# A change to a kernel

A Trainium2 kernel in Tile. Each change is traced through the code before it is run; then its result is given, and at the end why.

## The inputs

From the reference program:

~~~python
kernel_name = 'mk_recurrent_d2_jaxref_r8_d990b6'
~~~

The reference program's inputs, by name, type and shape:

~~~text
L0_attn_x: float32 [8, 1024, 128]
L0_attn_time_mix_k: float32 [1, 1, 128]
L0_attn_time_mix_v: float32 [1, 1, 128]
L0_attn_time_mix_r: float32 [1, 1, 128]
L0_attn_time_decay: float32 [16, 8]
L0_attn_time_first: float32 [16, 8]
L0_attn_Wk: float32 [128, 128]
L0_attn_Wv: float32 [128, 128]
L0_attn_Wr: float32 [128, 128]
L0_attn_Wo: float32 [128, 128]
L0_attn_ln_g: float32 [128]
L0_attn_ln_b: float32 [128]
L0_ffn_w_gate: float32 [352, 128]
L0_ffn_w_up: float32 [352, 128]
L0_ffn_w_down: float32 [128, 352]
L1_attn_Wq: float32 [1024, 128]
L1_attn_Wk: float32 [1024, 128]
L1_attn_Wv: float32 [1024, 128]
L1_attn_wq_conv: float32 [1024, 1, 4]
L1_attn_wk_conv: float32 [1024, 1, 4]
L1_attn_wv_conv: float32 [1024, 1, 4]
L1_attn_Wfa: float32 [128, 128]
L1_attn_Wfb: float32 [1024, 128]
L1_attn_Wb: float32 [8, 128]
L1_attn_Wga: float32 [128, 128]
L1_attn_Wgb: float32 [1024, 128]
L1_attn_A_log: float32 [8]
L1_attn_dt_bias: float32 [8, 128]
L1_attn_o_norm_w: float32 [128]
L1_attn_Wo: float32 [128, 1024]
L1_ffn_W1: float32 [4, 128, 512]
L1_ffn_b1: float32 [4, 512]
L1_ffn_W2: float32 [4, 512, 128]
L1_ffn_b2: float32 [4, 128]
L1_ffn_Wg: float32 [128, 4]
L1_ffn_bg: float32 [4]
~~~

## The kernel

This version passes the check below. Parts that the changes do not touch are left out, as marked.

~~~python
from contextlib import ExitStack
import concourse.bass as bass
import concourse.tile as tile
from concourse import mybir
from concourse._compat import with_exitstack
F32 = mybir.dt.float32
I32 = mybir.dt.int32
AF = mybir.ActivationFunctionType
ALU = mybir.AluOpType
AX = mybir.AxisListType
PSUM = bass.MemoryType.PSUM
DRAM = bass.MemoryType.DRAM
P = 128
NBP = 4
NC4 = 4
H = 8
LN_EPS = 1e-5
FI = 352
FCH = ((0, 128), (128, 128), (256, 96))
class K:
    def __init__(self, tc):
        self.tc = tc
        self.nc = tc.nc
    def t(self, pool, shape, tag, dt=F32):
        return pool.tile(shape, dt, name=tag, tag=tag)
def make_ident(nc, ident):
    nc.gpsimd.memset(ident, 0.0)
    nc.gpsimd.affine_select(out=ident, in_=ident, pattern=[[-1, P]], compare_op=ALU.not_equal,
                            fill=1.0, base=0, channel_multiplier=1)
def rsqrt(k, pool, v, n, tag):
    nc = k.nc
    y = k.t(pool, [P, n], tag + "_y")
    t = k.t(pool, [P, n], tag + "_nt")
    nc.vector.tensor_scalar(out=y.bitcast(I32), in0=v.bitcast(I32), scalar1=1, scalar2=None, op0=ALU.logical_shift_right)
    nc.vector.tensor_scalar(out=y.bitcast(I32), in0=y.bitcast(I32), scalar1=-1, scalar2=0x5F3759DF, op0=ALU.mult, op1=ALU.add)
    for _ in range(3):
        nc.gpsimd.tensor_tensor(out=t, in0=y, in1=y, op=ALU.mult)
        nc.gpsimd.tensor_tensor(out=t, in0=t, in1=v, op=ALU.mult)
        nc.gpsimd.tensor_scalar(out=t, in0=t, scalar1=-0.5, scalar2=1.5, op0=ALU.mult, op1=ALU.add)
        nc.gpsimd.tensor_tensor(out=y, in0=y, in1=t, op=ALU.mult)
    return y
# ... lines 42 to 60 left out
def load_weights(k, I, cst, c0, tmp, ps):
# ... lines 62 to 65 left out
    def w(name, shape, src=None, eng=None, pool=None):
        a = k.t(pool or cst, shape, name)
        (eng or nc.sync).dma_start(out=a, in_=src if src is not None else I[name])
        return a
# ... lines 70 to 78 left out
    dexp = k.t(c0, [P, 1], "dexp")
    nc.scalar.activation(out=dexp, in_=td, func=AF.Exp)
    nc.vector.tensor_copy(k.decay, dexp.to_broadcast([P, 256]))
    k.tf = w("tf", [P, 1], pool=c0)
# ... lines 83 to 110 left out
    for i, (o, n) in enumerate(FCH):
        pt = k.t(ps, [P, 512], "g")
        nc.tensor.transpose(pt[:n, :P], r[:, o:o + n], k.ident)
        nc.scalar.copy(k.wdq[:n, i, :], pt[:n, :P])
    k.cw = w("conv", [P, 2, H, 4])
    k.wfa = w("wfaT", [P, P])
    k.wfb = w("wfbT", [P, 1024])
# ... lines 118 to 120 left out
    k.negA = k.t(cst, [P, H], "negA")
    nc.scalar.activation(out=k.negA, in_=al, func=AF.Exp)
    nc.vector.tensor_scalar(out=k.negA, in0=k.negA, scalar1=-1.0, scalar2=None, op0=ALU.mult)
    k.dt = w("dt", [P, H])
# ... lines 125 to 129 left out
def value_weights(k, I, D, pool):
    nc = k.nc
    for i in range(4):
        wv = k.t(pool, [P, 256], "wv0")
        nc.sync.dma_start(out=wv, in_=I["wqkvT"][:, 2, 256 * i:256 * i + 256])
        cv = k.t(pool, [P, 4, 256], "cv0")
        nc.sync.dma_start(out=cv, in_=I["convv"][:, :, 256 * i:256 * i + 256].to_broadcast([P, 4, 256]))
        nc.vector.tensor_tensor(out=cv, in0=cv, in1=wv.unsqueeze(1).to_broadcast([P, 4, 256]), op=ALU.mult)
        nc.sync.dma_start(out=D["wv"][i], in_=cv)
def layer0(k, I, D, ctx):
    tc, nc = k.tc, k.nc
    wk = ctx.enter_context(tc.tile_pool(name="p1", bufs=2))
    st1 = ctx.enter_context(tc.tile_pool(name="p1s", bufs=2))
    ps = ctx.enter_context(tc.tile_pool(name="ps1", bufs=8, space=PSUM))
# ... lines 144 to 147 left out
    G = lambda: k.t(ps, [P, 512], "g")
    for bp in range(NBP):
        prev = None
        for c in range(NC4):
# ... lines 152 to 167 left out
            for i in range(3):
# ... lines 169 to 171 left out
                nc.tensor.matmul(q3, lhsT=k.w0b[:, i, :], rhs=xnT[:, :, 0:256], start=False, stop=True)
                pr.append(q)
            kk = k.t(wk, [P, 512], "k0")
            nc.scalar.copy(kk, pr[0])
# ... lines 176 to 188 left out
            for j in range(4):
                nc.tensor.transpose(po[:, P * j:P * j + P], o[:, P * j:P * j + P], k.ident)
            mv = stats(k, st1, [po[:, P * j:P * j + P] for j in range(4)], "lno")
            vo = k.t(st1, [P, 4], "vo")
            nc.vector.tensor_scalar(out=vo, in0=mv[:, :, 1], scalar1=LN_EPS, scalar2=None, op0=ALU.add)
# ... lines 194 to 208 left out
            for j in range(4):
                pg, pu = G(), G()
                nc.tensor.matmul(pg[:, :FI], lhsT=xqT[:, P * j:P * j + P], rhs=k.wgq[:, 0, :], start=True, stop=True)
                nc.tensor.matmul(pu[:, :FI], lhsT=xqT[:, P * j:P * j + P], rhs=k.wgq[:, 1, :], start=True, stop=True)
                nc.scalar.activation(out=h[:, j, :], in_=pg[:, :FI], func=AF.Silu)
                nc.vector.tensor_tensor(out=h[:, j, :], in0=h[:, j, :], in1=pu[:, :FI], op=ALU.mult)
            hv = h.rearrange("p j f -> p (j f)")
# ... lines 216 to 228 left out
            gg = k.t(wk, [P, 512], "g0")
            nc.scalar.activation(out=gg, in_=pd, func=AF.Silu)
            sv = s.rearrange("p j c -> p (j c)")
            nc.vector.tensor_mul(gg, gg, sv)
# ... lines 233 to 242 left out
            nc.sync.dma_start(out=D["xTp"][:, 2 * bp:2 * bp + 2, 3 + 256 * c:3 + 256 * c + 256], in_=xp)
def stats(k, pool, srcs, tag):
    nc = k.nc
    n = len(srcs)
    st = k.t(pool, [P, n, 6], tag + "_st")
    mv = k.t(pool, [P, n, 2], tag + "_mv")
    for j, s in enumerate(srcs):
        nc.vector.bn_stats(out=st[:, j, :], in_=s)
        nc.vector.bn_aggr(out=mv[:, j, :], in_=st[:, j, :])
    return mv
def layernorm(k, pool, wk, x, tag):
    nc = k.nc
    mv = stats(k, pool, [x[:, j, :] for j in range(4)], tag)
    v = k.t(pool, [P, 4], tag + "_v")
    nc.vector.tensor_scalar(out=v, in0=mv[:, :, 1], scalar1=LN_EPS, scalar2=None, op0=ALU.add)
    rs = rsqrt(k, pool, v, 4, tag)
    xn = k.t(wk, [P, 4, P], tag + "_xn")
    for j in range(4):
        nc.vector.tensor_scalar(out=xn[:, j, :], in0=x[:, j, :], scalar1=mv[:, j, 0:1], scalar2=rs[:, j:j + 1],
                                op0=ALU.subtract, op1=ALU.mult)
    return xn
def view(a, off, dims):
    return bass.AP(tensor=a.tensor, offset=a.offset + off, ap=[a.ap[0], *dims])
class Attn:
    def __init__(self, k, I, D, out, ctx):
        self.k, self.I, self.D, self.out = k, I, D, out
        tc, nc = k.tc, k.nc
        E = ctx.enter_context
        pool = lambda name, bufs, **kw: E(tc.tile_pool(name=name, bufs=bufs, **kw))
        self.sb = pool("sb", 1)
        self.pj = pool("pj", 1, space=PSUM)
        self.lv = pool("lv", 1, space=PSUM)
        self.ep = pool("ep", 1, space=PSUM)
        self.gp = pool("gp", 2, space=PSUM)
        self.st = pool("st", 2, space=PSUM)
        self.dr = pool("dr2", 2, space=DRAM)
        self.S = [self.t([P, H, P], "S%d" % b) for b in range(2)]
        self.vf = [self.t([P, 8, P], "vf%d" % i) for i in range(2)]
        self.af = [self.t([P, 8, P], "af%d" % i) for i in range(2)]
        self.vt = self.t([P, 8, 64], "vt")
        self.vb = self.t([P, 1024], "vb")
        self.U = self.t([P, 1024], "U")
        for a in self.vf + self.af + [self.vt, self.vb, self.U]:
            nc.gpsimd.memset(a, 0.0)
        nc.gpsimd.memset(self.vb[:, 0:1024:33], 1.0)
        self.nv = 0
        self.last = None
    def t(self, shape, tag, bufs=1):
        return self.sb.tile(shape, F32, name=tag, tag=tag, bufs=bufs)
    def G(self):
        return self.k.t(self.gp, [P, 512], "g")
    def E(self):
        return self.k.t(self.ep, [P, 512], "e")
    def Q(self):
        return self.k.t(self.st, [P, 512], "q")
    def tab(self, inst):
        if self.last is not None:
            self.k.tc.add_manual_dep(inst.ins, self.last.name,
                                     mybir.DependencyInfo(mybir.DependencyClass.NoSync, mybir.DependencyReason.DATA),
                                     reason="table order")
        self.last = inst.ins
    def run(self, batches):
        todo = [(n, i) for n in range(len(batches)) for i in range(4)]
        Bs = {}
        def batch(n):
            if n not in Bs:
                Bs[n] = self.prep(batches[n])
            return Bs[n]
        ahead = 5
        def do(f, p):
            if 0 <= p < len(todo):
                f(batch(todo[p][0]), todo[p][1])
        for p in range(-ahead - 2, len(todo)):
            do(self.gates, p)
            do(self.state, p)
            do(self.decays, p + ahead + 1)
            do(self.softplus, p + ahead + 2)
            do(self.levels, p + ahead)
            if p % 4 != 3:
                do(self.merge, p + 1)
            do(self.expert, p)
            do(self.output, p)
            if p % 4 == 3:
                do(self.merge, p + 1)
            do(self.keys, p + ahead + 1)
            do(self.values, p + 1)
    def prep(self, g):
        k, nc = self.k, self.k.nc
        bp, c = g // 4, g % 4
        B = {"g": g}
        xp = B["xp"] = self.t([P, 2, 260], "xp", 3)
        nc.sync.dma_start(out=xp, in_=self.D["xTp"][:, 2 * bp:2 * bp + 2, 256 * c:256 * c + 260])
        fa = B["fa"] = self.t([P, 512], "fa")
        pf = self.E()
        nc.tensor.matmul(pf.rearrange("p (b t) -> p b t", b=2), lhsT=k.wfa, rhs=xp[:, :, 4:260], start=True, stop=True)
        nc.scalar.copy(fa, pf)
        pb = self.E()
        for j in range(4):
            nc.tensor.matmul(pb[:, 8 * j:8 * j + 8], lhsT=self.tok(xp, j), rhs=k.wb, start=True, stop=True)
        be = B["beta"] = self.t([P, 4, H], "beta", 3)
        bv = be.rearrange("p j h -> p (j h)")
        self.tab(nc.scalar.activation(out=bv, in_=pb[:, :32], func=AF.Sigmoid))
        B["ssk"] = self.t([P, H, 4], "ssk", 3)
        B["ssq"] = self.t([P, H, 4], "ssq", 3)
        dt = lambda shape, tag: self.k.t(self.dr, shape, tag)
        B["dM"] = dt([4, 8, 4, 32, 162], "dM")
        B["dB"] = dt([4, P, 8, 96], "dB")
        B["dK"] = dt([4, P, 8, P], "dK")
        B["pairs"] = [{} for _ in range(4)]
        return B
    @staticmethod
    def tok(xp, j, shift=0):
        o = 3 - shift + P * (j % 2)
        return xp[:, j // 2, o:o + P]
    def keys(self, B, i):
        k, nc = self.k, self.k.nc
        V = nc.vector
        r = B["pairs"][i]
        F = r["F"] = self.t([P, 2, 2, 512], "F", 6)
        wd = r["wd"] = self.t([P, 2, 8], "wd", 3)
        w2 = self.t([P, 2, 256], "wqk")
        nc.sync.dma_start(out=w2, in_=self.I["wqkvT"][:, 0:2, 256 * i:256 * i + 256])
        for hl in range(2):
            h = 2 * i + hl
            for n in range(2):
                q = 1 - n
                pp = k.t(self.pj, [P, 2, 512], "pj")
                for b in range(2):
                    nc.tensor.matmul(pp[:, b, :259], lhsT=w2[:, q, P * hl:P * hl + P], rhs=B["xp"][:, b, 0:259], start=True, stop=True)
                yt = self.t([P, 512], "y", 3)
                y = yt.rearrange("p (b t) -> p b t", b=2)
                w = k.cw[:, q, h, :]
                nc.scalar.activation(out=y, in_=pp[:, :, 3:259], func=AF.Copy, scale=w[:, 3:4])
                for j in range(3):
                    V.scalar_tensor_tensor(out=y, in0=pp[:, :, j:j + 256], scalar=w[:, j:j + 1], in1=y, op0=ALU.mult, op1=ALU.add)
                self.tab(nc.scalar.activation(out=F[:, n, hl, :], in_=yt, func=AF.Silu))
        for hl in range(2):
            h = 2 * i + hl
            pp = k.t(self.pj, [P, 2, 512], "pj")
            pk, pq = pp[:, 0, :], pp[:, 1, :]
            for j in range(4):
                cs = slice(P * j, P * j + P)
                nc.tensor.transpose(pk[:, cs], F[:, 0, hl, cs], k.ident)
                nc.tensor.transpose(pq[:, cs], F[:, 1, hl, cs], k.ident)
            kn = self.t([P, 512], "y", 3)
            nc.scalar.copy(kn, pk)
            jk = self.t([P, P], "junk")
            jd = self.t([P, P], "junkd")
            for j in range(4):
                cs = slice(P * j, P * j + P)
                nc.scalar.activation(out=jk, in_=pk[:, cs], func=AF.Square, accum_out=B["ssk"][:, h, j:j + 1])
                nc.scalar.activation(out=jk, in_=pq[:, cs], func=AF.Square, accum_out=B["ssq"][:, h, j:j + 1])
                V.scalar_tensor_tensor(out=jd, in0=pq[:, cs], scalar=1.0, in1=kn[:, cs], op0=ALU.mult,
                                       op1=ALU.mult, accum_out=wd[:, 1, 4 * hl + j:4 * hl + j + 1])
        v = self.t([P, 8], "kv_v", 2)
        V.tensor_scalar(out=v, in0=B["ssk"][:, 2 * i:2 * i + 2, :].rearrange("p h j -> p (h j)"), scalar1=128e-6,
                        scalar2=None, op0=ALU.add)
        rv = self.t([P, 8], "kv_r", 2)
        V.reciprocal(rv, v)
        V.tensor_tensor(out=wd[:, 0].rearrange("p (h j) -> p h j", h=2), in0=rv.rearrange("p (h j) -> p h j", h=2),
                        in1=B["beta"][:, :, 2 * i:2 * i + 2].rearrange("p j h -> p h j"), op=ALU.mult)
        y = rsqrt(k, self.sb, v, 8, "kv")
        ik = r["ik"] = self.t([P, 8], "ik", 8)
        nc.gpsimd.tensor_tensor(out=ik, in0=y, in1=v, op=ALU.mult)
    def softplus(self, B, i):
        k, nc = self.k, self.k.nc
        V = nc.vector
        r = B["pairs"][i]
        RR = r["sp"] = self.t([P, 1024], "R")
        EE = self.t([P, 1024], "E")
        for hl in range(2):
            h = 2 * i + hl
            cs = slice(512 * hl, 512 * hl + 512)
            pz = self.E()
            nc.tensor.matmul(pz, lhsT=k.wfb[:, P * h:P * h + P], rhs=B["fa"], start=True, stop=True)
            dt = k.dt[:, h:h + 1]
            nc.scalar.activation(out=EE[:, cs], in_=pz, func=AF.Abs, bias=dt)
            nc.scalar.activation(out=RR[:, cs], in_=pz, func=AF.Relu, bias=dt)
        self.tab(nc.scalar.activation(out=EE, in_=EE, func=AF.Exp, scale=-1.0))
        for hl in range(2):
            cs = slice(512 * hl, 512 * hl + 512)
            L = self.t([P, 512], "L")
            self.tab(nc.scalar.activation(out=L, in_=EE[:, cs], func=AF.Ln, bias=1.0))
            V.tensor_add(RR[:, cs], RR[:, cs], L)
            L = self.t([P, 512], "L")
            V.tensor_scalar(out=L, in0=EE[:, cs], scalar1=1.0, scalar2=-1.0, op0=ALU.add, op1=ALU.add)
            V.tensor_sub(EE[:, cs], EE[:, cs], L)
        V.tensor_add(RR, RR, EE)
    def decays(self, B, i):
        k, nc = self.k, self.k.nc
        r = B["pairs"][i]
        a = r["a"] = self.t([P, 1024], "a", 2)
        for hl in range(2):
            h = 2 * i + hl
            cs = slice(512 * hl, 512 * hl + 512)
            self.tab(nc.scalar.activation(out=a[:, cs], in_=r["sp"][:, cs], func=AF.Exp, scale=k.negA[:, h:h + 1]))
    def levels(self, B, i):
        k, nc = self.k, self.k.nc
        V = nc.vector
        r = B["pairs"][i]
        F, tot = r["F"], r["a"]
        M = self.t([P, 8, 162], "M")
        nc.scalar.copy(M[:, :, 80:162:81], r["wd"].rearrange("p q u -> p u q"))
        KB = self.t([P, 1024], "KB")
        A = self.t([P, 8, 96], "A")
        V.tensor_tensor(out=KB, in0=F[:, 0].rearrange("p h t -> p (h t)"), in1=tot, op=ALU.mult)
        Fm = F.rearrange("p i h t -> p i (h t)")
        for l in range(7):
            hh = 1 << l
            if l % 2 == 0:
                la = k.t(self.lv, [P, 512], "lv")
            for u in range(8):
                o = la[:, 256 * (l % 2) + 32 * u:256 * (l % 2) + 32 * u + 32]
                if l < 5:
                    for qd in range(4):
                        cs = slice(P * u + 32 * qd, P * u + 32 * qd + 32)
                        rh = Fm[:, :, cs].rearrange("p i (n s t) -> p i n s t", s=2, t=hh)[:, :, :, 1, :]
                        nc.tensor.matmul(o[32 * qd:32 * qd + 32].rearrange("p (i n t) -> p i n t", i=2, t=hh),
                                         lhsT=KB[:, cs], rhs=rh, start=True, stop=True, tile_position=(0, 32 * qd))
                else:
                    if l == 6:
                        o = la[:, 64 * u:64 * u + 64]
                    for b in range(0, P, 2 * hh):
                        L = slice(P * u + b, P * u + b + hh)
                        R = slice(P * u + b + hh, P * u + b + 2 * hh)
                        nc.tensor.matmul(o[b:b + hh], lhsT=KB[:, L], rhs=Fm[:, 1, R], start=True, stop=True,
                                         tile_position=(0, b))
                        nc.tensor.matmul(o[b + hh:b + 2 * hh], lhsT=Fm[:, 0, R], rhs=KB[:, L], start=True, stop=True,
                                         tile_position=(0, b + hh))
            nb = 512 // hh
            tl, tr = tot[:, 0:2 * nb:2], tot[:, 1:2 * nb:2]
            Fr = Fm.rearrange("p i (n s t) -> p i n s t", s=2, t=hh)[:, :, :, 1, :]
            V.tensor_tensor(out=Fr, in0=Fr, in1=view(tl, 0, [[0, 2], [2, nb], [0, hh]]), op=ALU.mult)
            Kl = KB.rearrange("p (n s t) -> p n s t", s=2, t=hh)[:, :, 0, :]
            V.tensor_tensor(out=Kl, in0=Kl, in1=tr.unsqueeze(2).to_broadcast([P, nb, hh]), op=ALU.mult)
            nt = self.t([P, nb], "tot%d" % l, 8 if l == 6 else 1)
            V.tensor_tensor(out=nt, in0=tl, in1=tr, op=ALU.mult)
            tot = nt
            if l % 2 == 1:
                lv = la.rearrange("p (l u i e) -> p i l u e", l=2, u=8, i=2)
                for q in range(2):
                    o = 81 * q + 16 * (l - 1)
                    if l < 5:
                        nc.scalar.copy(M[:, :, o:o + 32].rearrange("p u (l e) -> p l u e", l=2), lv[:, q])
                    else:
                        nc.scalar.copy(M[:, :, o:o + 16], lv[:, q, 0])
            if l == 5:
                nc.scalar.copy(A[:, :, 0:32], la[:, 256:512].rearrange("p (u e) -> p u e", u=8))
            if l == 6:
                nc.scalar.copy(A[:, :, 32:96], la.rearrange("p (u e) -> p u e", u=8))
        r["gam"] = tot
        for qd in range(4):
            nc.sync.dma_start(out=B["dM"][i, :, qd].rearrange("u s e -> s u e"), in_=M[32 * qd:32 * qd + 32])
        nc.sync.dma_start(out=B["dB"][i], in_=A)
        kb = self.t([P, 8, P], "kbw")
        for hl in range(2):
            pk = k.t(self.lv, [P, 512], "lv")
            for j in range(4):
                nc.tensor.transpose(pk[:, P * j:P * j + P], KB[:, 512 * hl + P * j:512 * hl + P * j + P], k.ident)
            nc.scalar.copy(kb[:, 4 * hl:4 * hl + 4, :], pk.rearrange("p (u d) -> p u d", u=4))
        nc.sync.dma_start(out=B["dK"][i], in_=kb)
        if i == 3:
            self.solve(B)
    def solve(self, B):
        k, nc = self.k, self.k.nc
        V = nc.vector
        dM = B["dM"].rearrange("i u q s e -> (i u q) s e")
        U, vb = self.U, self.vb
        w = self.t([P, 32], "w")
        wn = self.t([P, 32], "wn")
        vb3 = vb.rearrange("p (a b) -> p a b", a=32)
        def fill(q):
            for half in range(2):
                pk = self.t([P, 16 * 81], "pk")
                nc.sync.dma_start(out=pk.rearrange("p (s e) -> p s e", s=16), in_=dM[:, 16 * half:16 * half + 16, 81 * q:81 * q + 81])
                o = 16 * half
                if q == 0:
                    nc.scalar.copy(w[:, o:o + 16], pk[:, 80:16 * 81:81])
                    nc.scalar.mul(wn[:, o:o + 16], w[:, o:o + 16], -1.0)
                else:
                    nc.scalar.copy(U[:, 33 * o:33 * o + 16 * 33 - 32:33], pk[:, 80:16 * 81:81])
                for l in range(5 - half):
                    hh = 1 << l
                    nb = max(8 // hh, 1)
                    src = view(pk, 16 * l + (8 if half else 0), [[2 * hh * 81 + hh, nb], [81, hh], [1, hh]])
                    dst = view(U, 33 * o + hh, [[2 * hh * 32 + 2 * hh, nb], [32, hh], [1, hh]])
                    if q == 0:
                        V.tensor_tensor(out=dst, in0=src, in1=view(wn, o, [[2 * hh, nb], [1, hh], [0, hh]]), op=ALU.mult)
                    else:
                        nc.scalar.copy(dst, src)
        fill(0)
        for t in range(1, 8):
            tmp = self.t([P, 1024], "tmp")
            tv = tmp[:, :4 * t * t].rearrange("p (z a b) -> p z a b", z=4, b=t)
            V.tensor_tensor(out=tv, in0=view(vb, 0, [[264, 4], [32, t], [1, t]]),
                            in1=view(U, t, [[264, 4], [0, t], [32, t]]), op=ALU.mult)
            V.tensor_reduce(out=view(vb, t, [[264, 4], [32, t]]), in_=tv, axis=AX.X, op=ALU.add)
        Z = self.t([P, 256], "Z")
        for n in (8, 16):
            hn = n // 2
            for z in range(32 // (2 * n)):
                o = z * 2 * n * 33
                for t0 in range(0, n, hn):
                    for i0 in range(0, n, min(n, 1024 // (hn * (t0 + hn)))):
                        ni = min(n, 1024 // (hn * (t0 + hn)))
                        nk = t0 + hn
                        tmp = self.t([P, 1024], "tmp")
                        tv = tmp[:, :ni * hn * nk].rearrange("p (i t k) -> p i t k", t=hn, k=nk)
                        V.tensor_tensor(out=tv, in0=view(U, o + n + 32 * i0, [[32, ni], [0, hn], [1, nk]]),
                                        in1=view(vb, o + 33 * n + t0, [[0, ni], [1, hn], [32, nk]]), op=ALU.mult)
                        V.tensor_reduce(out=view(Z, n * i0 + t0, [[n, ni], [1, hn]]), in_=tv, axis=AX.X, op=ALU.add)
                for i0 in range(0, n, hn):
                    nk = n - i0
                    nt = min(n, 1024 // (hn * nk))
                    for t0 in range(0, n, nt):
                        tmp = self.t([P, 1024], "tmp")
                        tv = tmp[:, :hn * nt * nk].rearrange("p (i t k) -> p i t k", t=nt, k=nk)
                        V.tensor_tensor(out=tv, in0=view(vb, o + 32 * i0 + i0, [[32, hn], [0, nt], [1, nk]]),
                                        in1=view(Z, n * i0 + t0, [[0, hn], [1, nt], [n, nk]]), op=ALU.mult)
                        V.tensor_reduce(out=view(vb, o + 32 * i0 + n + t0, [[32, hn], [1, nt]]), in_=tv, axis=AX.X, op=ALU.add)
        va = self.t([P, 1024], "tmp")
        V.tensor_tensor(out=va.rearrange("p (a b) -> p a b", a=32), in0=vb3, in1=w.unsqueeze(1).to_broadcast([P, 32, 32]), op=ALU.mult)
        vt = self.t([P, 16 * 81], "pk")[:, :1024]
        nc.scalar.copy(vt.rearrange("p (b a) -> p a b", a=32), va.rearrange("p (a b) -> p a b", a=32))
        fill(1)
        for nm, src in (("dV", va), ("dT", vt), ("dA", U)):
            B[nm] = k.t(self.dr, [4, 8, 4, 32, 32], nm)
            nc.sync.dma_start(out=B[nm].rearrange("i u q s t -> (i u q) (s t)"), in_=src)
    def merge(self, B, i):
        k, nc = self.k, self.k.nc
        r = B["pairs"][i]
        vf, af, vt = self.vf[self.nv % 2], self.af[self.nv % 2], self.vt
        self.nv += 1
        r["vf"], r["af"] = vf, af
        kb = r["kb"] = self.t([P, 8, P], "kb")
        nc.sync.dma_start(out=kb, in_=B["dK"][i])
        AK = self.t([P, 8, 96], "AK")
        nc.sync.dma_start(out=AK, in_=B["dB"][i])
        nc.sync.dma_start(out=af[0:64, :, 64:128], in_=B["dB"][i, 0:64, :, 32:96])
        for b in (0, 64):
            nc.sync.dma_start(out=af[b:b + 32, :, b + 32:b + 64], in_=B["dB"][i, b:b + 32, :, 0:32])
        for qd in range(4):
            rows = slice(32 * qd, 32 * qd + 32)
            nc.sync.dma_start(out=vf[rows, :, rows], in_=B["dV"][i, :, qd].rearrange("u s t -> s u t"))
            nc.sync.dma_start(out=af[rows, :, rows], in_=B["dA"][i, :, qd].rearrange("u s t -> s u t"))
            if qd < 3:
                cs = slice(32, 64) if qd == 1 else slice(0, 32)
                nc.sync.dma_start(out=vt[rows, :, cs], in_=B["dT"][i, :, qd].rearrange("u s t -> s u t"))
        fs = self.t([P, 8, 64], "fs")[:, :, 0:32]
        pf = self.G()
        for b in (0, 64):
            L, R = slice(b, b + 32), slice(b + 32, b + 64)
            for u in range(8):
                nc.tensor.matmul(pf[L, 32 * u:32 * u + 32], lhsT=AK[R, u, 0:32], rhs=vf[R, u, R], start=True, stop=True,
                                 tile_position=(b + 32, b))
            nc.scalar.mul(fs[L], pf[L, 0:256].rearrange("p (u t) -> p u t", u=8), -1.0)
        for b in (0, 64):
            L, R = slice(b, b + 32), slice(b + 32, b + 64)
            for u in range(8):
                nc.tensor.matmul(pf[L, 256 + 32 * u:288 + 32 * u], lhsT=vt[L, u, 0:32], rhs=fs[L, u, :], start=True, stop=True,
                                 tile_position=(b, b))
            nc.scalar.copy(vf[L, :, R], pf[L, 256:512].rearrange("p (u t) -> p u t", u=8))
        pt = self.G()
        L, R = slice(0, 32), slice(32, 64)
        for u in range(8):
            nc.tensor.matmul(pt[R, 32 * u:32 * u + 32], lhsT=fs[L, u, :], rhs=vt[L, u, 0:32], start=True, stop=True,
                             tile_position=(0, 32))
        nc.scalar.copy(vt[R, :, 0:32], pt[R, 0:256].rearrange("p (u t) -> p u t", u=8))
        L, R = slice(0, 64), slice(64, 128)
        f2 = self.t([P, 8, 64], "fs")
        pf = self.G()
        for u in range(8):
            nc.tensor.matmul(pf[L, 64 * u:64 * u + 64], lhsT=AK[R, u, 32:96], rhs=vf[R, u, R], start=True, stop=True,
                             tile_position=(64, 0))
        nc.scalar.mul(f2[L], pf[L].rearrange("p (u t) -> p u t", u=8), -1.0)
        pf = self.G()
        for u in range(8):
            nc.tensor.matmul(pf[L, 64 * u:64 * u + 64], lhsT=vt[L, u, :], rhs=f2[L, u, :], start=True, stop=True,
                             tile_position=(0, 0))
        nc.scalar.copy(vf[L, :, R], pf[L].rearrange("p (u t) -> p u t", u=8))
    def values(self, B, i):
        k, nc = self.k, self.k.nc
        wv = self.t([P, 4, 256], "wv")
        nc.sync.dma_start(out=wv, in_=self.D["wv"][i])
        vN = B["pairs"][i]["vN"] = self.t([P, 2, 2, 2, P], "vN", 2)
        for c in range(2):
            pv = self.E()
            for b in range(2):
                for j in range(4):
                    nc.tensor.matmul(pv[:, 256 * b:256 * b + 256], lhsT=self.tok(B["xp"], 2 * b + c, 3 - j), rhs=wv[:, j, :],
                                     start=(j == 0), stop=(j == 3))
            self.tab(nc.scalar.activation(out=vN[:, c].rearrange("p b h d -> p (b h d)"), in_=pv, func=AF.Silu))
    def state(self, B, i):
        k, nc = self.k, self.k.nc
        V = nc.vector
        r = B["pairs"][i]
        F, kb, vN, vf, af = r["F"], r["kb"], r["vN"], r["vf"], r["af"]
        if i == 0 and B["g"] % 4 == 0:
            for s in self.S:
                nc.gpsimd.memset(s, 0.0)
        so = r["so"] = self.t([P, 2, 2, 2], "so", 2)
        jk = self.t([P, P], "junk")
        Q = [(b, hl, slice(P * (2 * b + hl), P * (2 * b + hl) + P)) for b in range(2) for hl in range(2)]
        for c in range(2):
            cols = lambda q, hl, b: F[:, q, hl, P * (2 * b + c):P * (2 * b + c) + P]
            pr = self.Q()
            for b, hl, cs in Q:
                nc.tensor.matmul(pr[:, cs], lhsT=cols(0, hl, b), rhs=self.S[b][:, 2 * i + hl, :], start=True, stop=True)
            rr = self.t([P, 512], "rr")
            for b, hl, cs in Q:
                u = 4 * hl + 2 * b + c
                V.scalar_tensor_tensor(out=rr[:, cs], in0=vN[:, c, b, hl, :], scalar=r["ik"][:, u:u + 1], in1=pr[:, cs],
                                       op0=ALU.mult, op1=ALU.subtract)
            pu = self.Q()
            for b, hl, cs in Q:
                nc.tensor.matmul(pu[:, cs], lhsT=vf[:, 4 * hl + 2 * b + c, :], rhs=rr[:, cs], start=True, stop=True)
            u = self.t([P, 512], "u")
            nc.scalar.copy(u, pu)
            pq = self.Q()
            for b, hl, cs in Q:
                nc.tensor.matmul(pq[:, cs], lhsT=cols(1, hl, b), rhs=self.S[b][:, 2 * i + hl, :], start=True, stop=False)
                nc.tensor.matmul(pq[:, cs], lhsT=af[:, 4 * hl + 2 * b + c, :], rhs=u[:, cs], start=False, stop=True)
            pS = self.Q()
            for b, hl, cs in Q:
                nc.tensor.matmul(pS[:, cs], lhsT=kb[:, 4 * hl + 2 * b + c, :], rhs=u[:, cs], start=True, stop=True)
            for b, hl, cs in Q:
                S = self.S[b][:, 2 * i + hl, :]
                n = 4 * hl + 2 * b + c
                V.scalar_tensor_tensor(out=S, in0=S, scalar=r["gam"][:, n:n + 1], in1=pS[:, cs], op0=ALU.mult, op1=ALU.add)
            nc.scalar.copy(vN[:, c].rearrange("p b h d -> p (b h d)"), pq)
            for b, hl, cs in Q:
                nc.scalar.activation(out=jk, in_=vN[:, c, b, hl, :], func=AF.Square, accum_out=so[:, hl, b, c:c + 1])
    def gates(self, B, i):
        k, nc = self.k, self.k.nc
        if i == 0:
            ga = B["ga"] = self.t([P, 512], "ga")
            pg = self.G()
            nc.tensor.matmul(pg.rearrange("p (b t) -> p b t", b=2), lhsT=k.wga, rhs=B["xp"][:, :, 3:259], start=True, stop=True)
            nc.scalar.copy(ga, pg)
        wgb = self.t([P, 256], "wgb")
        nc.sync.dma_start(out=wgb, in_=self.I["wgbT"][:, 256 * i:256 * i + 256])
        B["pairs"][i]["sg"] = []
        for c in range(2):
            pg = self.G()
            for b in range(2):
                nc.tensor.matmul(pg[:, 256 * b:256 * b + 256], lhsT=B["ga"][:, P * (2 * b + c):P * (2 * b + c) + P], rhs=wgb,
                                 start=True, stop=True)
            sg = self.t([P, 512], "sg", 2)
            self.tab(nc.scalar.activation(out=sg, in_=pg, func=AF.Sigmoid))
            B["pairs"][i]["sg"].append(sg)
    def output(self, B, i):
        k, nc = self.k, self.k.nc
        V = nc.vector
        r = B["pairs"][i]
        o, so = r["vN"], r["so"]
        if i == 0:
            B["s1"] = self.t([P, 512], "s1")
        wo = self.t([P, 2, P], "wo")
        nc.sync.dma_start(out=wo, in_=self.I["wo1T"][:, 2 * i:2 * i + 2, :])
        nc.gpsimd.tensor_scalar(out=wo, in0=wo, scalar1=k.onw[:, 0:1], scalar2=None, op0=ALU.mult)
        v = self.t([P, 8], "ov", 2)
        nc.gpsimd.tensor_scalar(out=v, in0=B["ssq"][:, 2 * i:2 * i + 2, :].rearrange("p h j -> p (h j)"), scalar1=128e-5 * P,
                                scalar2=16384e-11 * P, op0=ALU.mult, op1=ALU.add)
        nc.gpsimd.tensor_tensor(out=v, in0=v, in1=so.rearrange("p h b c -> p (h b c)"), op=ALU.add)
        nc.gpsimd.tensor_scalar(out=v, in0=v, scalar1=1.0 / P, scalar2=None, op0=ALU.mult)
        y = rsqrt(k, self.sb, v, 8, "oy")
        pw = self.G()
        for c in range(2):
            sg = r["sg"][c]
            pt = self.G()
            for b in range(2):
                for hl in range(2):
                    cs = slice(P * (2 * b + hl), P * (2 * b + hl) + P)
                    n = 4 * hl + 2 * b + c
                    V.scalar_tensor_tensor(out=sg[:, cs], in0=o[:, c, b, hl, :], scalar=y[:, n:n + 1], in1=sg[:, cs],
                                           op0=ALU.mult, op1=ALU.mult)
                    nc.tensor.transpose(pt[:, cs], sg[:, cs], k.ident)
            oT = self.t([P, 512], "oT")
            nc.scalar.copy(oT, pt)
            for b in range(2):
                j = 2 * b + c
                for hl in range(2):
                    nc.tensor.matmul(pw[:, P * j:P * j + P], lhsT=oT[:, P * (2 * b + hl):P * (2 * b + hl) + P], rhs=wo[:, hl, :],
                                     start=(hl == 0), stop=(hl == 1))
        if i == 0:
            nc.scalar.copy(B["s1"], pw)
        else:
            V.tensor_tensor(out=B["s1"], in0=B["s1"], in1=pw, op=ALU.add)
        if i == 3:
            self.combine(B)
    def route(self, B):
        k, nc = self.k, self.k.nc
        V = nc.vector
        xp = B["xp"]
        pl = self.E()
        for j in range(4):
            nc.tensor.matmul(pl[:, 4 * j:4 * j + 4], lhsT=self.tok(xp, j), rhs=k.wg, start=True, stop=True)
        lg = self.t([P, 4, 4], "lg")
        V.tensor_tensor(out=lg, in0=pl[:, 0:16].rearrange("p (j e) -> p j e", j=4),
                        in1=k.bg.unsqueeze(1).to_broadcast([P, 4, 4]), op=ALU.add)
        mx = self.t([P, 4], "mx")
        V.tensor_reduce(out=mx, in_=lg, axis=AX.X, op=ALU.max)
        oh = B["oh"] = self.t([P, 4, 4], "oh")
        V.tensor_tensor(out=oh, in0=lg, in1=mx.unsqueeze(2).to_broadcast([P, 4, 4]), op=ALU.is_equal)
        free = self.t([P, 4], "free")
        V.tensor_scalar(out=free, in0=oh[:, :, 0], scalar1=-1.0, scalar2=1.0, op0=ALU.mult, op1=ALU.add)
        for e in range(1, 4):
            V.tensor_tensor(out=oh[:, :, e], in0=oh[:, :, e], in1=free, op=ALU.mult)
            if e < 3:
                V.tensor_tensor(out=free, in0=free, in1=oh[:, :, e], op=ALU.subtract)
        acc = B["acc"] = self.t([P, 512], "acc")
        po = self.E()
        ohT = self.t([P, 512], "w2")[:4]
# ... lines 756 to 762 left out
    def expert(self, B, e):
        k, nc = self.k, self.k.nc
        V = nc.vector
# ... lines 766 to 772 left out
        for b in range(2):
            hT = []
            for f in range(4):
                ph = self.E()
                nc.tensor.matmul(ph[:, :256], lhsT=w1[:, P * f:P * f + P], rhs=xp[:, b, 3:259], start=True, stop=True)
                hf = self.t([P, 256], "hf", 4)
                self.tab(nc.scalar.activation(out=hf, in_=ph[:, :256], func=AF.Gelu, bias=k.b1[:, e, f:f + 1]))
                hT.append(hf)
            py = self.E()
            for j in range(2):
# ... lines 783 to 789 left out
    def combine(self, B):
        nc = self.k.nc
        V = nc.vector
        acc = B["acc"]
        self.tab(nc.scalar.activation(out=acc, in_=acc, func=AF.Silu))
        x2 = self.t([P, 512], "w1")
        nc.sync.dma_start(out=x2, in_=self.D["x2"][B["g"]].rearrange("p j c -> p (j c)"))
# ... lines 797 to 803 left out
def tile_recurrent_d2(ctx, tc, I, out, debug=None):
    k = K(tc)
    E = ctx.enter_context
    cst = E(tc.tile_pool(name="cst", bufs=1))
    dr = E(tc.tile_pool(name="dr", bufs=1, space=DRAM))
    D = {"x2": k.t(dr, [16, P, 4, P], "dx2"), "wv": k.t(dr, [4, P, 4, 256], "dwv"), "xTp": k.t(dr, [P, 8, 1028], "dxTp")}
    with ExitStack() as c1:
        c0 = c1.enter_context(tc.tile_pool(name="c0", bufs=1))
        with tc.tile_pool(name="tmp", bufs=2) as tmp, tc.tile_pool(name="ps0", bufs=2, space=PSUM) as ps:
# ... lines 813 to 818 left out
_OUTS = [((8, 1024, 128), "float32")]
def lay(inputs):
# ... lines 821 to 832 left out
    d["wqkvT"] = c(np.stack([g["L1_attn_W" + n].T for n in "qkv"], 1))
    d["conv"] = c(np.stack([g["L1_attn_w%s_conv" % n].reshape(8, 128, 4).transpose(1, 0, 2) for n in "qk"], 1))
    d["convv"] = c(g["L1_attn_wv_conv"].reshape(1024, 4).T).reshape(1, 4, 1024)
    d["wfaT"], d["wfbT"], d["wbT"] = c(g["L1_attn_Wfa"].T), c(g["L1_attn_Wfb"].T), c(g["L1_attn_Wb"].T)
# ... lines 837 to 845 left out
def kernel(**inputs):
# ... lines 847 to 850 left out
    for name, a in lay(inputs).items():
        arrays[f"in_{name}_dram"] = a
        I[name] = nc.dram_tensor(f"in_{name}_dram", a.shape, mybir.dt.from_np(a.dtype), kind="ExternalInput").ap()
    shape, dtype = _OUTS[0]
    out = nc.dram_tensor("out_0_dram", shape, F32, kind="ExternalOutput").ap()
# ... lines 856 to 860 left out
~~~

## The check

Each version is built for the chip and then run in the instruction-level simulator with its race detector on. The run must end, and the outputs must be finite and agree with the reference within bounds. A version can fail by a data race, a semaphore race, a deadlock, NaN or inf, wrong values, a read of memory that it has not written, or a refusal by the build. The simulator fills memory that was never written with NaN and refuses most reads of bytes that still belong to an earlier tile. Tile gives a tile its slot at its first write; tiles of one tag take their slots in the order in which the code first writes them, while other ready work may be reordered; a deadlock over slots is found when the kernel is built.

## Change 1, to the kernel above

~~~diff
--- before.py
+++ after.py
@@ -313,19 +313,25 @@
             if 0 <= p < len(todo):
                 f(batch(todo[p][0]), todo[p][1])
         for p in range(-ahead - 2, len(todo)):
-            do(self.gates, p)
+            do(self.silu, p + ahead)
+            do(self.values_act, p)
+            do(self.gates_act, p)
+            do(self.decays, p + ahead)
+            do(self.softplus, p + ahead + 1)
             do(self.state, p)
-            do(self.decays, p + ahead + 1)
-            do(self.softplus, p + ahead + 2)
+            do(self.stats, p + ahead)
             do(self.levels, p + ahead)
+            do(self.ship, p + ahead)
             if p % 4 != 3:
                 do(self.merge, p + 1)
             do(self.expert, p)
             do(self.output, p)
             if p % 4 == 3:
                 do(self.merge, p + 1)
-            do(self.keys, p + ahead + 1)
+            do(self.conv, p + ahead + 1)
             do(self.values, p + 1)
+            do(self.gates, p + 1)
+            do(self.rates, p + ahead + 2)
     def prep(self, g):
         k, nc = self.k, self.k.nc
         bp, c = g // 4, g % 4
@@ -354,28 +360,38 @@
     def tok(xp, j, shift=0):
         o = 3 - shift + P * (j % 2)
         return xp[:, j // 2, o:o + P]
-    def keys(self, B, i):
-        k, nc = self.k, self.k.nc
-        V = nc.vector
-        r = B["pairs"][i]
-        F = r["F"] = self.t([P, 2, 2, 512], "F", 6)
-        wd = r["wd"] = self.t([P, 2, 8], "wd", 3)
+    def conv(self, B, i):
+        k, nc = self.k, self.k.nc
+        V = nc.vector
+        r = B["pairs"][i]
         w2 = self.t([P, 2, 256], "wqk")
         nc.sync.dma_start(out=w2, in_=self.I["wqkvT"][:, 0:2, 256 * i:256 * i + 256])
+        r["y"] = []
         for hl in range(2):
-            h = 2 * i + hl
             for n in range(2):
                 q = 1 - n
                 pp = k.t(self.pj, [P, 2, 512], "pj")
                 for b in range(2):
                     nc.tensor.matmul(pp[:, b, :259], lhsT=w2[:, q, P * hl:P * hl + P], rhs=B["xp"][:, b, 0:259], start=True, stop=True)
-                yt = self.t([P, 512], "y", 3)
+                yt = self.t([P, 512], "y", 4)
                 y = yt.rearrange("p (b t) -> p b t", b=2)
-                w = k.cw[:, q, h, :]
+                w = k.cw[:, q, 2 * i + hl, :]
                 nc.scalar.activation(out=y, in_=pp[:, :, 3:259], func=AF.Copy, scale=w[:, 3:4])
                 for j in range(3):
                     V.scalar_tensor_tensor(out=y, in0=pp[:, :, j:j + 256], scalar=w[:, j:j + 1], in1=y, op0=ALU.mult, op1=ALU.add)
-                self.tab(nc.scalar.activation(out=F[:, n, hl, :], in_=yt, func=AF.Silu))
+                r["y"].append(yt)
+    def silu(self, B, i):
+        r = B["pairs"][i]
+        F = r["F"] = self.t([P, 2, 2, 512], "F", 6)
+        for hl in range(2):
+            for n in range(2):
+                self.tab(self.k.nc.scalar.activation(out=F[:, n, hl, :], in_=r["y"][2 * hl + n], func=AF.Silu))
+    def stats(self, B, i):
+        k, nc = self.k, self.k.nc
+        V = nc.vector
+        r = B["pairs"][i]
+        F = r["F"]
+        wd = r["wd"] = self.t([P, 2, 8], "wd", 3)
         for hl in range(2):
             h = 2 * i + hl
             pp = k.t(self.pj, [P, 2, 512], "pj")
@@ -384,7 +400,7 @@
                 cs = slice(P * j, P * j + P)
                 nc.tensor.transpose(pk[:, cs], F[:, 0, hl, cs], k.ident)
                 nc.tensor.transpose(pq[:, cs], F[:, 1, hl, cs], k.ident)
-            kn = self.t([P, 512], "y", 3)
+            kn = self.t([P, 512], "L")
             nc.scalar.copy(kn, pk)
             jk = self.t([P, P], "junk")
             jd = self.t([P, P], "junkd")
@@ -404,12 +420,11 @@
         y = rsqrt(k, self.sb, v, 8, "kv")
         ik = r["ik"] = self.t([P, 8], "ik", 8)
         nc.gpsimd.tensor_tensor(out=ik, in0=y, in1=v, op=ALU.mult)
-    def softplus(self, B, i):
-        k, nc = self.k, self.k.nc
-        V = nc.vector
+    def rates(self, B, i):
+        k, nc = self.k, self.k.nc
         r = B["pairs"][i]
         RR = r["sp"] = self.t([P, 1024], "R")
-        EE = self.t([P, 1024], "E")
+        EE = r["E"] = self.t([P, 1024], "E")
         for hl in range(2):
             h = 2 * i + hl
             cs = slice(512 * hl, 512 * hl + 512)
@@ -418,6 +433,11 @@
             dt = k.dt[:, h:h + 1]
             nc.scalar.activation(out=EE[:, cs], in_=pz, func=AF.Abs, bias=dt)
             nc.scalar.activation(out=RR[:, cs], in_=pz, func=AF.Relu, bias=dt)
+    def softplus(self, B, i):
+        k, nc = self.k, self.k.nc
+        V = nc.vector
+        r = B["pairs"][i]
+        RR, EE = r["sp"], r["E"]
         self.tab(nc.scalar.activation(out=EE, in_=EE, func=AF.Exp, scale=-1.0))
         for hl in range(2):
             cs = slice(512 * hl, 512 * hl + 512)
@@ -442,7 +462,6 @@
         r = B["pairs"][i]
         F, tot = r["F"], r["a"]
         M = self.t([P, 8, 162], "M")
-        nc.scalar.copy(M[:, :, 80:162:81], r["wd"].rearrange("p q u -> p u q"))
         KB = self.t([P, 1024], "KB")
         A = self.t([P, 8, 96], "A")
         V.tensor_tensor(out=KB, in0=F[:, 0].rearrange("p h t -> p (h t)"), in1=tot, op=ALU.mult)
@@ -491,8 +510,7 @@
             if l == 6:
                 nc.scalar.copy(A[:, :, 32:96], la.rearrange("p (u e) -> p u e", u=8))
         r["gam"] = tot
-        for qd in range(4):
-            nc.sync.dma_start(out=B["dM"][i, :, qd].rearrange("u s e -> s u e"), in_=M[32 * qd:32 * qd + 32])
+        r["M"] = M
         nc.sync.dma_start(out=B["dB"][i], in_=A)
         kb = self.t([P, 8, P], "kbw")
         for hl in range(2):
@@ -501,6 +519,12 @@
                 nc.tensor.transpose(pk[:, P * j:P * j + P], KB[:, 512 * hl + P * j:512 * hl + P * j + P], k.ident)
             nc.scalar.copy(kb[:, 4 * hl:4 * hl + 4, :], pk.rearrange("p (u d) -> p u d", u=4))
         nc.sync.dma_start(out=B["dK"][i], in_=kb)
+    def ship(self, B, i):
+        nc = self.k.nc
+        M = B["pairs"][i]["M"]
+        nc.scalar.copy(M[:, :, 80:162:81], B["pairs"][i]["wd"].rearrange("p q u -> p u q"))
+        for qd in range(4):
+            nc.sync.dma_start(out=B["dM"][i, :, qd].rearrange("u s e -> s u e"), in_=M[32 * qd:32 * qd + 32])
         if i == 3:
             self.solve(B)
     def solve(self, B):
@@ -624,14 +648,18 @@
         k, nc = self.k, self.k.nc
         wv = self.t([P, 4, 256], "wv")
         nc.sync.dma_start(out=wv, in_=self.D["wv"][i])
-        vN = B["pairs"][i]["vN"] = self.t([P, 2, 2, 2, P], "vN", 2)
+        pp = B["pairs"][i]["pv"] = k.t(self.pj, [P, 2, 512], "pj")
         for c in range(2):
-            pv = self.E()
+            pv = pp[:, c, :]
             for b in range(2):
                 for j in range(4):
                     nc.tensor.matmul(pv[:, 256 * b:256 * b + 256], lhsT=self.tok(B["xp"], 2 * b + c, 3 - j), rhs=wv[:, j, :],
                                      start=(j == 0), stop=(j == 3))
-            self.tab(nc.scalar.activation(out=vN[:, c].rearrange("p b h d -> p (b h d)"), in_=pv, func=AF.Silu))
+    def values_act(self, B, i):
+        r = B["pairs"][i]
+        vN = r["vN"] = self.t([P, 2, 2, 2, P], "vN", 2)
+        for c in range(2):
+            self.tab(self.k.nc.scalar.activation(out=vN[:, c].rearrange("p b h d -> p (b h d)"), in_=r["pv"][:, c, :], func=AF.Silu))
     def state(self, B, i):
         k, nc = self.k, self.k.nc
         V = nc.vector
@@ -681,15 +709,20 @@
             nc.scalar.copy(ga, pg)
         wgb = self.t([P, 256], "wgb")
         nc.sync.dma_start(out=wgb, in_=self.I["wgbT"][:, 256 * i:256 * i + 256])
-        B["pairs"][i]["sg"] = []
+        B["pairs"][i]["pg"] = []
         for c in range(2):
             pg = self.G()
             for b in range(2):
                 nc.tensor.matmul(pg[:, 256 * b:256 * b + 256], lhsT=B["ga"][:, P * (2 * b + c):P * (2 * b + c) + P], rhs=wgb,
                                  start=True, stop=True)
+            B["pairs"][i]["pg"].append(pg)
+    def gates_act(self, B, i):
+        r = B["pairs"][i]
+        r["sg"] = []
+        for pg in r["pg"]:
             sg = self.t([P, 512], "sg", 2)
-            self.tab(nc.scalar.activation(out=sg, in_=pg, func=AF.Sigmoid))
-            B["pairs"][i]["sg"].append(sg)
+            self.tab(self.k.nc.scalar.activation(out=sg, in_=pg, func=AF.Sigmoid))
+            r["sg"].append(sg)
     def output(self, B, i):
         k, nc = self.k, self.k.nc
         V = nc.vector
~~~

### Trace

1. Hunks in order.
   - `run`: adds `silu`, `values_act`, `gates_act`, `stats`, `ship`, `conv` and `rates`. It moves `decays` to p+5, `softplus` to p+6 and `gates` to p+1.
   - `keys` splits into `conv` (tag `y`, 3 to 4 slots, PSUM `pj`), `silu` (tag `F`) and `stats` (`wd`, `pj`, `junk`; `kn` moves to tag `L`).
   - `softplus` splits into `rates` (`R`, `E`, PSUM `e`) and `softplus`.
   - `levels` loses the `wd` copy and the `dM` stores. `ship` gets them, with the call to `solve`.
   - `values` writes `pj` instead of `e`. `values_act` writes `vN`.
   - `gates` keeps two `g` PSUM tiles in `r["pg"]`. `gates_act` writes `sg`.

2. Do all producers come before their consumers?
   - p=-7: `rates(0)`, with `prep` of batch 0.
   - p=-6: `softplus(0)`, `conv(0)`, `rates(1)`.
   - p=-5: `silu(0)`, `decays(0)`, `softplus(1)`, `stats(0)`, `levels(0)`, `ship(0)`, `conv(1)`, `rates(2)`.
   - p=-2: `ship(3)` runs `solve`.
   - p=-1: `merge(0)`, `values(0)`, `gates(0)`.
   - p=0: `values_act(0)`, `gates_act(0)`, `state(0)`.
   - Middle trip p=9: `silu(14)`, `values_act(9)`, `decays(14)`, `softplus(15)`, `state(9)`, `conv(15)`, `values(10)`, `gates(10)`, `rates(16)`.
   - At the last p, `if 0 <= p < len(todo)` drops the lookahead calls, and the final items were produced on earlier trips. Each key (`y`, `F`, `wd`, `sp`, `E`, `a`, `pv`, `pg`, `M`) is set before it is read.

3. Does `levels` spoil F before `stats` reads it? `levels` scales `Fr` in place. `stats(p+5)` is written before `levels(p+5)`, so its transposes see the unscaled F, as in the old `keys`. The late copy `M[:, :, 80:162:81]` fills columns 80 and 161. `levels` fills 0..79 and 81..160 (o = 81q+16(l-1): widths 32, 32, 16). All 162 columns are therefore written before the `dM` stores, and the columns are disjoint.

4. Tag `R` has one slot. At the end of trip p, `rates(p+7)` first writes a new R, while `decays(p+6)` reads the previous R on trip p+1. Trip -6 gives the case: the Relu of `rates(1)` stands in the code before `decays(0)`, which still needs R of pair 0. Is this a cycle?
   - The Relu waits for the release of R0, and the release depends on every accessor, `decays(0)` included.
   - `decays(0)` needs `softplus(0)` (trip -6), an `a` slot, and the `tab` chain: `silu(0)`, and in steady state also `values_act` and `gates_act`.
   - Abs and Relu in `rates` are not passed to `tab`, so the chain does not pin `decays` behind them.
   - What the blocked Relu holds: `pz` in the single `e` slot, its own E tile, and the second half of `rates`.
   - Does anything between it and `decays` use `e`? `silu` uses none. `values_act` reads `pj`, and `gates_act` reads `g`. `prep` uses `e` only when `rates` first opens a batch, at p+7=4n, before that `rates` and after the previous `decays`.
   - `expert` uses `e` after `decays` on its trip. `softplus(1)` does need the new R, but it follows `decays(0)` in the chain.
   - The first-write order inside each tag is kept, and `decays` is ready work that may move ahead. No edge runs back, so no cycle forms.

5. Had the old `values` still taken `self.E()`, it would share `e`. The new one uses `pj`. Order on `pj` in one trip: `stats` two tiles, `conv` four tiles, `values` one tile held until `values_act` on the next trip. The next `pj` writer is `stats(p+6)`, after `values_act(p+1)`. `silu(p+6)` stands before `values_act(p+1)` in the chain and needs `conv(p+6)`, which precedes `values(p+1)` on `pj`. That closes the tag.

6. Tag `g` has two slots. `gates(p+1)` takes one for `ga` when i==0 and copies it out, then takes two and keeps both. The next `g` request is `merge` or `output` on trip p+1, both after `gates_act(p+1)`. `sg` needs both slots of pair p, last used in `output(p)`, which is earlier. `ga` of the next batch is written at p%4==3 after all `gates` of the old batch. The count fits exactly.

7. Other slots.
   - `y`: four tiles per `conv`, four slots, all read by `silu` on the next trip before the next `conv`.
   - `F`: F(p+5) is written before `state(p)` and `levels(p+5)`. Live pairs are p..p+5, which is six, and there are six slots.
   - `vN`: vN(p) needs vN(p-2), released by `output(p-2)`.
   - `a`: a(p+5) needs a(p+3), done in `levels(p+3)`.
   - `E`: `rates(p+7)` follows `softplus(p+6)`.
   - `L`: the two `softplus` tiles per half finish before `stats` writes `kn`. `softplus(p+6)` needs R(p+6), freed by `decays(p+5)` and not by `stats`.
   - `tot6` needs six of eight, `ik` six of eight, `wd` one of three.
   - `junk`: `state` first writes it before `stats`.

8. Batch buffers. `prep(n)` runs at p=4n-7. With three slots it needs `xp`(n-3), last used by item 4n-9, which is past. `fa`(n-1) is last read by `rates(4n-1)` on the trip before. `dB`: dB(n) is first written at p=4n-5, and dB(n-2) is last read by `merge(4n-5)` at p=4n-6. `dM`(n-2) was consumed at p=4n-10. These all hold.

9. Operands. `pp[:, c, :]` is one 2 KiB bank, with a [P,512] fp32 output written in two 256-column groups. Each group finishes before the next starts in that bank, so the bit clearing of a first matmul, which the Trainium skill's PSUM page describes, does no harm. ScalarE may read PSUM. No GpSimd operand moves there. Method `stats` does not shadow the module function, since `layernorm` looks up the global name. PSUM stays 2+1+1+2+2 = 8 banks.

10. Space: `y` grows by 2048 B, so the printed tags are added in bytes.
    - S, vf, af, vt, vb, U: 34816. xp, fa, beta, ssk, ssq: 9440, giving 44256. F 49152, wd 192, wqk 2048, y 8192: 103840.
    - junk, junkd, kv tiles, ik: 1472, giving 105312. R, E, L, a: 18432, giving 123744.
    - M, KB, A, tot, kbw: 20736, giving 144480. w, wn, pk, tmp, Z: 10560, giving 155040.
    - kb, AK, fs, wv, vN, so, rr, u: 25664, giving 180704. ga, wgb, sg: 7168. s1, wo, ov, oy, oT: 5248. The sum is 193120.
    - Route tiles 192, acc, w1, w2, hf 10240: 203552. Constants are about 6144: roughly 209700.
    - The skill's SBUF page gives about 208 KiB usable, 212992 B, leaving near 3.3 KB. Tags in the left-out parts of `expert`, `route` and `combine` are not known, so the total cannot be closed and some risk stays.

11. Races: the removed code carried no hand-written waits, and Tile makes every semaphore. `tab` edges are ordering on ScalarE only, and data edges are tracked apart from them. The 16 `dM` stores still precede the `fill` loads through the DRAM tile, and `solve` follows the stores of i==3.

12. Weighing: no certain fault appears. The riskiest new access is the R write in `rates` ahead of `decays`. It is closed by the Relu being outside `self.tab` and by nothing before `decays` using `e`. Second is the small SBUF margin against unprinted tags. The forecast is a pass, with deadlock or lack of space as the remaining doubts.

Verdict before the run: it passes the check (chance of passing: 80 in 100).

### Result

The version passed the check.

## Why change 1 passed

A near version produced NaN or inf:

~~~text
NonfiniteError: tmp_6136 has 9 nonfinite elements, 0.03587372448979592%
~~~

From that version to this one:

~~~diff
--- before.py
+++ after.py
@@ -320,6 +320,6 @@
             do(self.softplus, p + ahead + 1)
             do(self.state, p)
+            do(self.stats, p + ahead)
             do(self.levels, p + ahead)
-            do(self.stats, p + ahead)
             do(self.ship, p + ahead)
             if p % 4 != 3:
@@ -391,5 +391,6 @@
         V = nc.vector
         r = B["pairs"][i]
-        F, wd = r["F"], r["wd"]
+        F = r["F"]
+        wd = r["wd"] = self.t([P, 2, 8], "wd", 3)
         for hl in range(2):
             h = 2 * i + hl
@@ -462,5 +463,4 @@
         F, tot = r["F"], r["a"]
         M = self.t([P, 8, 162], "M")
-        r["wd"] = self.t([P, 2, 8], "wd", 3)
         KB = self.t([P, 1024], "KB")
         A = self.t([P, 8, 96], "A")
~~~

The in-place decay inside `levels` is the place that could most easily have broken. It runs `V.tensor_tensor(out=Fr, in0=Fr, ...)`, while `stats` transposes `F[:, 0, hl, cs]` and `F[:, 1, hl, cs]` to form `ssk`, `ssq` and `wd`. Between accesses that conflict, as these to `F` do, Tile keeps whichever order the code writes. `do(self.stats, p + ahead)` before `do(self.levels, p + ahead)` therefore takes the norms from undecayed keys. The rule comes from the code.

The near version called `levels` first. Its accesses were ordered, but `stats` read decayed rows. `ssk` shrank, and `V.reciprocal(rv, v)` came out too large, with only the 128e-6 term as a floor. `ship` put that weight into column 80, and `fill(0)` multiplied it into `U`.

The message fits: 9 elements at 0.035873725% give 25088, which is 128 × 196. That is `tmp[:, :4 * t * t]` at t = 7, the last trip of the first substitution loop in `solve`. Likely the substitution grew over its steps until fp32 overflowed. The message does not name the instruction or show the values of `w`.

On a chip. No chip run of this version is shown, and a pass in the simulator leaves that open.

The trace in hindsight. The forecast was right. Step 3 decided it: it asked whether `levels` spoils F before `stats` reads it, and closed that by the call order.

Step 7 is false in "`tot6` needs six of eight, `ik` six of eight". `state(p)` stands before the `stats(p+5)` and `levels(p+5)` that write the new tiles, so five pairs, p+1 to p+5, are live.

Step 10 guessed "Constants are about 6144" over left-out lines. The pass settles that the build found space and no slot deadlock.

To carry over. When one method is split and its parts are called at new places, find each tile that a later stage scales in place, and check that every statistic taken from the unscaled data is still called before that stage.
